# A change to a kernel

A Trainium2 kernel in Tile for eight cores. Each change is traced through the code before it is run; then its result is given, and at the end why.

## The inputs

From the reference program:

~~~python
kernel_name = 'mk_hybrid_d1_jaxref_r8_ca2995'
~~~

The reference program's inputs, by name, type and shape, before any split over the cores:

~~~text
L0_attn_a_x: bfloat16 [4, 1024, 128]
L0_attn_a_Wq: bfloat16 [128, 128]
L0_attn_a_Wk: bfloat16 [128, 128]
L0_attn_a_Wv: bfloat16 [128, 128]
L0_attn_a_Wo: bfloat16 [128, 128]
L0_attn_b_Wq: bfloat16 [128, 128]
L0_attn_b_bq: bfloat16 [128]
L0_attn_b_Wk: bfloat16 [128, 128]
L0_attn_b_bk: bfloat16 [128]
L0_attn_b_Wv: bfloat16 [128, 128]
L0_attn_b_bv: bfloat16 [128]
L0_attn_b_Wa: bfloat16 [16, 128]
L0_attn_b_ba: bfloat16 [16]
L0_attn_b_Wb: bfloat16 [16, 128]
L0_attn_b_bb: bfloat16 [16]
L0_attn_b_conv_q: bfloat16 [128, 1, 4]
L0_attn_b_conv_k: bfloat16 [128, 1, 4]
L0_attn_b_conv_v: bfloat16 [128, 1, 4]
L0_attn_b_Wo: bfloat16 [128, 128]
L0_attn_b_bo: bfloat16 [128]
L0_ffn_gate_w: bfloat16 [128, 8]
L0_ffn_w1: bfloat16 [8, 128, 256]
L0_ffn_w2: bfloat16 [8, 256, 128]
L0_ffn_w3: bfloat16 [8, 128, 256]
~~~

## The kernel

This version passes the check below. Parts that the changes do not touch are left out, as marked.

~~~python
import contextlib
import numpy as np
import ml_dtypes
import concourse.bass as bass
import concourse.tile as tile
from concourse import mybir
BF = mybir.dt.bfloat16
F32 = mybir.dt.float32
FP = mybir.dt.float16
ACT = mybir.ActivationFunctionType
OP = mybir.AluOpType
AX = mybir.AxisListType
def input_shard_spec():
    return {"L0_attn_a_x": (("core_a", "core_b"), None, None)}
def _pack(d, dt):
    offs, cols, o = {}, [], 0
    for k, v in d.items():
        offs[k] = (o, v.shape[1])
        cols.append(v)
        o += v.shape[1]
    return np.concatenate(cols, 1).astype(dt), offs
def _constants():
    bf = {"ident": np.eye(128)}
    cb = np.zeros((128, 512))
    for h in range(16):
        g, j = divmod(h, 4)
        cb[h * 8:h * 8 + 8, g * 128 + j * 32:g * 128 + j * 32 + 8] = np.eye(8) - 0.125
    bf["cb"] = cb
    bmq = np.zeros((128, 128))
    bmk = np.zeros((128, 128))
    selc = np.zeros((128, 4))
    for j in range(4):
        bmq[32 * j:32 * j + 8, 32 * j + 8:32 * j + 10] = 1.0
        bmk[32 * j:32 * j + 8, 32 * j + 8] = 1.0
        selc[32 * j + 8, j] = 1.0
    bf["bmq"] = bmq
    bf["bmk"] = bmk
    bf["selc"] = selc
    bf["bo"] = np.kron(np.eye(16), np.ones((8, 8)))
    bf["j8z"] = np.concatenate([np.tile(np.eye(8), (16, 1)), np.zeros((128, 8))], 1)
# ... lines 41 to 46 left out
    f = {"ident": np.eye(128), "j8": np.tile(np.eye(8), (16, 1)),
         "mhalf": np.full((128, 8), -0.5), "half": np.full((128, 8), 0.5), "ee": np.full((128, 8), np.e)}
    km = np.zeros((128, 128))
    qv = np.zeros((128, 1))
    kv = np.zeros((128, 1))
    for j in range(4):
        km[32 * j + 8, 32 * j + 9] = -1.0
        km[32 * j + 8, 32 * j + 10] = -3.5
        qv[32 * j + 10] = 1.0
        kv[32 * j + 9] = -3.5
        kv[32 * j + 10] = 88.0
    f.update(km=km, qvec=qv, kvec=kv)
    core = np.zeros((8, 128, 32), np.float32)
    for r in range(8):
        core[r, :, r ^ 1] = float(r & 1)
        core[r, :, 8 + (r ^ 1)] = float(1 - (r & 1))
    return _pack(bf, ml_dtypes.bfloat16) + _pack(f, np.float32) + (core.reshape(1024, 32), se.astype(ml_dtypes.bfloat16))
def kernel(tc, ins, outs):
    nc = tc.nc
    V, S, G, T = nc.vector, nc.scalar, nc.gpsimd, nc.tensor
# ... lines 67 to 71 left out
    EPS = 1e-5
# ... lines 73 to 75 left out
    cp = es.enter_context(tc.tile_pool(name="const", bufs=1))
    wp = es.enter_context(tc.tile_pool(name="work", bufs=1))
    sp = es.enter_context(tc.tile_pool(name="small", bufs=4))
    x = [wp.tile([128, 4, 128], BF, name="x%d" % i) for i in range(2)]
# ... lines 80 to 82 left out
    cst = cp.tile([128, blob.shape[1]], BF, name="cst")
    wa = [cp.tile([128, 128], BF, name="wa%d" % i) for i in range(4)]
    S.dma_start(out=wa[0][:], in_=ins["L0_attn_a_Wq"][:, :])
    S.dma_start(out=cst[:], in_=cb_d[:, :])
    S.dma_start(out=wa[1][:], in_=ins["L0_attn_a_Wk"][:, :])
    cstf = cp.tile([128, fblob.shape[1]], F32, name="cstf")
    S.dma_start(out=cstf[:], in_=fb_d[:, :])
    S.dma_start(out=wa[2][:], in_=ins["L0_attn_a_Wv"][:, :])
    S.dma_start(out=wa[3][:], in_=ins["L0_attn_a_Wo"][:, :])
    def C(k):
        o, n = offs[k]
        return cst[:, o:o + n]
    def CF(k):
        o, n = foffs[k]
        return cstf[:, o:o + n]
    vv = wp.tile([128, 8, 16, 32], FP, name="vv")
    G.memset(vv[:], 1.0)
    Q = nc.sync
    gw = cp.tile([128, 8], BF, name="gw")
    Q.dma_start(out=gw[:], in_=ins["L0_ffn_gate_w"][:, :])
    w1 = cp.tile([128, 8, 256], BF, name="w1")
    w3 = cp.tile([128, 8, 256], BF, name="w3")
    w2 = cp.tile([128, 8, 2, 128], BF, name="w2")
# ... lines 106 to 108 left out
    sele = cp.tile([8, 1024], BF, name="sele")
    Q.dma_start(out=sele[:], in_=se_d[:, :])
    ctab = cp.tile([128, 32], F32, name="ctab")
    Q.dma_start(out=ctab[:], in_=core_d[bass.ds(pid * 128, 128), :])
    wb = cp.tile([128, 4, 128], BF, name="wb")
    for i, k in enumerate(("Wq", "Wk", "Wv", "Wo")):
        Q.dma_start(out=wb[:, i, :], in_=ins["L0_attn_b_" + k][:, :])
    wab = cp.tile([16, 2, 128], BF, name="wab")
    Q.dma_start(out=wab[:, 0, :], in_=ins["L0_attn_b_Wa"][:, :])
    Q.dma_start(out=wab[:, 1, :], in_=ins["L0_attn_b_Wb"][:, :])
    bias_bf = cp.tile([128, 16], BF, name="bias_bf")
# ... lines 120 to 123 left out
    gbias = cp.tile([16, 2], BF, name="gbias")
    Q.dma_start(out=gbias[:, 0:1], in_=ins["L0_attn_b_ba"][:].unsqueeze(1))
    Q.dma_start(out=gbias[:, 1:2], in_=ins["L0_attn_b_bb"][:].unsqueeze(1))
    borow = cp.tile([1, 128], BF, name="borow")
    Q.dma_start(out=borow[:], in_=ins["L0_attn_b_bo"][:].unsqueeze(0))
    ident = C("ident")
    idt = cp.tile([128, 128], FP, name="idt")
    identh = idt[:]
    nident = cp.tile([128, 128], BF, name="nident")
    ones = cp.tile([128, 128], BF, name="ones")
    G.memset(ones[:], 1.0)
    def layernorm(srcs, dsts, tag, mid=None):
        n = len(srcs)
        mv = sp.tile([128, n, 2], F32, name="mv", tag="mv" + tag, bufs=1)
        for k in range(n):
            st = sp.tile([128, 6], F32, name="bst", tag="bst")
            V.bn_stats(out=st[:], in_=srcs[k])
            V.bn_aggr(out=mv[:, k, :], in_=st[:])
        rs = sp.tile([128, n], F32, name="rs", tag="rs" + tag, bufs=1)
        V.tensor_scalar(out=rs[:], in0=mv[:, :, 1], scalar1=EPS, scalar2=None, op0=OP.add)
        G.tensor_tensor(out=rs[:], in0=rs[:], in1=CF("mhalf")[:, 0:n], op=OP.pow)
        if mid:
            mid()
        for k in range(n):
            V.tensor_scalar(out=dsts[k], in0=srcs[k], scalar1=mv[:, k, 0:1], scalar2=rs[:, k:k + 1],
                            op0=OP.subtract, op1=OP.mult)
    x1 = wp.tile([128, 4, 128], F32, name="x1")
    x2 = wp.tile([128, 4, 128], F32, name="x2")
    wbT = cp.tile([128, 3, 128], BF, name="wbT")
    woT = cp.tile([128, 128], BF, name="woT")
    gateT = cp.tile([128, 2, 128], BF, name="gateT")
    bias = cp.tile([128, 16], F32, name="bias")
    gb = cp.tile([128, 2], F32, name="gb")
    dconv = cp.tile([128, 12, 128], BF, name="dconv")
    be8 = cp.tile([128, 8, 128], BF, name="be8")
    xn = [wp.tile([128, 4, 128], FP, name="xn%d" % i) for i in range(2)]
    xnT = [wp.tile([128, 512], FP, name="xnT%d" % i) for i in range(2)]
    wqT = wp.tile([128, 512], FP, name="wqT")
    wkT = wp.tile([128, 512], FP, name="wkT")
    wvT = wp.tile([128, 128], BF, name="wvT")
    qT = [wp.tile([128, 512], FP, name="qT%d" % g) for g in range(4)]
    kT = [wp.tile([128, 1024], FP, name="kT%d" % g) for g in range(4)]
    wopad = wp.tile([128, 4, 4, 32], BF, name="wopad")
    wopT = wp.tile([128, 4, 128], BF, name="wopT")
    G.memset(wopad[:], 0.0)
    G.tensor_copy(out=wopad[:, :, :, 16:24], in_=wa[3][:].rearrange("p (g j d) -> p g j d", g=4, j=4))
    G.tensor_copy(out=wopad[:, :, :, 0:8], in_=wa[3][:].rearrange("p (g j d) -> p g j d", g=4, j=4))
    oT = wp.tile([128, 4, 512], FP, name="oT")
    recs = wp.tile([128, 4, 16], F32, name="recs")
    with tc.tile_pool(name="attA", bufs=1) as ap, tc.psum_pool(name="psA", bufs=1) as pp, \
            tc.manual_schedule(engines={mybir.EngineType.PE, mybir.EngineType.Activation, mybir.EngineType.DVE}):
        def misc(shape, dt=F32, name="ms"):
            return pp.tile(shape, dt, name=name, tag="ms", bufs=1)
        def pkt():
            return pp.tile([128, 2, 512], F32, name="pk", tag="pk", bufs=1)
        def trans(i, eng):
            pt = pp.tile([128, 4, 128], FP, name="ptr", tag="sc", bufs=2)
            for k in range(4):
                T.transpose(pt[:, k, :], xn[i][:, k, :], identh)
            if eng is S:
                S.copy(out=xnT[i][:], in_=pt[:])
            else:
                V.tensor_copy(out=xnT[i][:], in_=pt[:])
        layernorm([x[0][:, k, :] for k in range(4)], [xn[0][:, k, :] for k in range(4)], "a0", mid=lambda: V.tensor_copy(out=idt[:], in_=ident))
        ps = misc([128, 512])
        T.matmul(ps[:], lhsT=wa[0][:], rhs=C("cb"), start=True, stop=True)
        S.copy(out=wqT[:], in_=ps[:])
        pk = pkt()
        T.matmul(pk[:, 0, :], lhsT=wa[1][:], rhs=C("cb"), start=True, stop=True)
        S.copy(out=wkT[:], in_=pk[:, 0, :])
        T.matmul(pk[:, 1, 0:128], lhsT=wa[2][:], rhs=ident, start=True, stop=True)
        S.copy(out=wvT[:], in_=pk[:, 1, 0:128])
        trans(0, S)
        layernorm([x[1][:, k, :] for k in range(4)], [xn[1][:, k, :] for k in range(4)], "a1")
        trans(1, V)
        def kbias(g, km):
            pv = misc([128, 1])
            T.matmul(pv[:], lhsT=CF("km"), rhs=km, start=True, stop=True)
            kb = ap.tile([128, 1], F32, name="kb", tag="kb", bufs=2)
            V.tensor_tensor(out=kb[:], in0=pv[:], in1=CF("kvec"), op=OP.add)
            return kb
        def project0():
            r7 = float(1.0 / np.sqrt(7.0))
            sq = ap.tile([128, 3, 512], FP, name="sq", tag="sq", bufs=2)
            km = ap.tile([128, 3], F32, name="km0")
            pk = pkt()
            ps = misc([128, 512])
            for i in range(2):
                T.matmul(pk[:, i, :], lhsT=wkT[:, 0:128], rhs=xnT[i][:], start=True, stop=True)
                S.activation(out=sq[:, 1 + i, :], in_=pk[:, i, :], func=ACT.Square, scale=r7)
            T.matmul(ps[:], lhsT=wqT[:, 0:128], rhs=xnT[0][:], start=True, stop=True)
            S.activation(out=sq[:, 0, :], in_=ps[:], func=ACT.Square, scale=r7)
            for i in range(2):
                T.matmul(pk[:, i, :], lhsT=C("bmk"), rhs=sq[:, 1 + i, :], start=False, stop=True, skip_group_check=True)
                V.tensor_reduce(out=km[:, i:i + 1], in_=pk[:, i, :], op=OP.max, axis=AX.X)
            V.tensor_tensor(out=km[:, 2:3], in0=km[:, 0:1], in1=km[:, 1:2], op=OP.max)
            T.matmul(ps[:], lhsT=C("bmq"), rhs=sq[:, 0, :], start=False, stop=True, skip_group_check=True)
            S.activation(out=qT[0][:], in_=ps[:], func=ACT.Identity, bias=CF("qvec"))
            kb = kbias(0, km[:, 2:3])
            V.tensor_scalar(out=kT[0][:, 0:256], in0=pk[:, 0, 0:256], scalar1=kb[:], scalar2=None, op0=OP.add)
            V.tensor_scalar(out=kT[0][:, 256:512], in0=pk[:, 0, 256:512], scalar1=kb[:], scalar2=None, op0=OP.add)
            return lambda: V.tensor_scalar(out=kT[0][:, 512:1024], in0=pk[:, 1, :], scalar1=kb[:], scalar2=None, op0=OP.add)
        def project(g):
            ps = misc([128, 512])
            T.matmul(ps[:], lhsT=wqT[:, g * 128:(g + 1) * 128], rhs=xnT[0][:], start=True, stop=True)
            pk = pkt()
            for i in range(2):
                T.matmul(pk[:, i, :], lhsT=wkT[:, g * 128:(g + 1) * 128], rhs=xnT[i][:], start=True, stop=True)
            sq = ap.tile([128, 3, 512], FP, name="sq", tag="sq", bufs=2)
            s7 = ap.tile([128, 3, 512], FP, name="s7", tag="s7", bufs=2)
            V.tensor_scalar(out=s7[:, 0, :], in0=ps[:], scalar1=float(1.0 / 7.0), scalar2=None, op0=OP.mult)
            V.tensor_tensor(out=sq[:, 0, :], in0=ps[:], in1=s7[:, 0, :], op=OP.mult)
            yield
            V.tensor_scalar(out=s7[:, 1:3, :], in0=pk[:], scalar1=float(1.0 / 7.0), scalar2=None, op0=OP.mult)
            V.tensor_tensor(out=sq[:, 1:3, :], in0=pk[:], in1=s7[:, 1:3, :], op=OP.mult)
            yield
            T.matmul(ps[:], lhsT=C("bmq"), rhs=sq[:, 0, :], start=False, stop=True, skip_group_check=True)
            V.tensor_scalar(out=qT[g][:], in0=ps[:], scalar1=CF("qvec"), scalar2=None, op0=OP.add)
            yield
            yield
            for i in range(2):
                T.matmul(pk[:, i, :], lhsT=C("bmk"), rhs=sq[:, 1 + i, :], start=False, stop=True, skip_group_check=True)
            km = ap.tile([128, 1], F32, name="km", tag="km", bufs=2)
            V.tensor_reduce(out=km[:], in_=pk[:].rearrange("p a b -> p (a b)"), op=OP.max, axis=AX.X)
            yield
            yield
            kb = kbias(g, km[:])
            V.tensor_scalar(out=kT[g][:], in0=pk[:].rearrange("p a b -> p (a b)"), scalar1=kb[:], scalar2=None, op0=OP.add)
        def values(i):
            ps = misc([128, 512])
            for kt in range(4):
                T.matmul(ps[:, kt * 128:(kt + 1) * 128], lhsT=xnT[i][:, kt * 128:(kt + 1) * 128], rhs=wvT[:], start=True, stop=True)
            pv = ps[:].rearrange("p (t h d) -> p t h d", t=4, d=8)
            V.tensor_copy(out=vv[:, 4 * i:4 * i + 4, :, 0:8], in_=pv)
            V.tensor_tensor(out=vv[:, 4 * i:4 * i + 4, :, 16:24], in0=pv, in1=vv[:, 4 * i:4 * i + 4, :, 0:8], op=OP.subtract)
            yield
        def prep_wo():
            ps = misc([128, 4, 128])
            for g in range(4):
                T.matmul(ps[:, g, :], lhsT=wopad[:, g, :, :], rhs=ident, start=True, stop=True)
            V.tensor_copy(out=wopT[:], in_=ps[:])
            yield
        def prep_b():
            ps = misc([128, 4, 128])
            for i in range(4):
                T.matmul(ps[:, i, :], lhsT=wb[:, i, :], rhs=ident, start=True, stop=True)
            V.tensor_copy(out=wbT[:], in_=ps[:, 0:3, :])
            V.tensor_copy(out=woT[:], in_=ps[:, 3, :])
            yield
            ps = misc([128, 512])
            for i in range(2):
                T.matmul(ps[:, i * 128:(i + 1) * 128], lhsT=wab[:, i, :], rhs=C("rep")[0:16, :], start=True, stop=True)
            T.matmul(ps[:, 256:258], lhsT=C("rep")[0:16, :], rhs=gbias[:], start=True, stop=True)
            V.tensor_copy(out=gateT[:], in_=ps[:, 0:256].rearrange("p (a b) -> p a b", a=2))
            V.tensor_copy(out=gb[:], in_=ps[:, 256:258])
            V.tensor_scalar(out=nident[:], in0=ident, scalar1=-1.0, scalar2=None, op0=OP.mult)
            yield
        CH = 2
        units = [(g, kt, j) for g in range(4) for kt in range(8) for j in range(4)]
        av = {}
        done = []
        def finish_group(g):
            asb = ap.tile([128, 512], FP, name="asb", tag="asb", bufs=2)
            V.tensor_scalar(out=asb[:], in0=av[g][:], scalar1=float(2.0 ** -10), scalar2=None, op0=OP.mult)
            yield
            pd = misc([128, 4, 4])
            for k in range(4):
                T.matmul(pd[:, k, :], lhsT=asb[:, k * 128:(k + 1) * 128], rhs=C("selc"), start=True, stop=True)
            V.reciprocal(out=recs[:, g, :], in_=pd[:].rearrange("p a b -> p (a b)"))
            rh = ap.tile([128, 16, 2], BF, name="rh", tag="rh", bufs=2)
            V.tensor_copy(out=rh[:, :, 0], in_=recs[:, g, :])
            V.tensor_tensor(out=rh[:, :, 1], in0=recs[:, g, :], in1=rh[:, :, 0], op=OP.subtract)
            rx = ap.tile([128, 2, 16, 32], BF, name="rx", tag="rx", bufs=2)
            for i in range(2):
                V.tensor_copy(out=rx[:, i], in_=rh[:, :, i].unsqueeze(2).to_broadcast([128, 16, 32]))
            yield
            yield
            pr = misc([128, 4, 128])
            for k in range(4):
                for i in range(2):
                    T.matmul(pr[:, k, :], lhsT=rx[:, i, 4 * k:4 * k + 4, :].rearrange("p a b -> p (a b)"), rhs=ident,
                             start=(i == 0), stop=(i == 1))
            V.tensor_tensor(out=oT[:, g, :], in0=asb[:], in1=pr[:].rearrange("p a b -> p (a b)"), op=OP.mult)
            yield
        def flush(items):
            for (g, kt, j, pt, idx) in items:
                if (kt, j) == (0, 0):
                    av[g] = pp.tile([128, 512], F32, name="av", tag="av", bufs=1)
                T.matmul(av[g][32 * j:32 * j + 32, :], lhsT=vv[:, kt, 4 * g + j, :], rhs=pt[:, idx, :],
                         start=(kt == 0), stop=(kt == 7), tile_position=(0, 32 * j))
                if (kt, j) == (7, 3):
                    done.append(g)
        late = project0()
        bg = []
        def step():
            while bg:
                try:
                    next(bg[0])
                    return
                except StopIteration:
                    bg.pop(0)
        def late_k():
            late()
            yield
        bg += [late_k(), values(0), values(1), project(1), prep_wo(), project(2), prep_b(), project(3)]
        pending = []
        for ci, c0 in enumerate(range(0, len(units), CH)):
            us = units[c0:c0 + CH]
            ps = pp.tile([128, CH, 512], F32, name="sc", tag="sc", bufs=2)
            for idx, (g, kt, j) in enumerate(us):
                T.matmul(ps[:, idx, :], lhsT=kT[g][32 * j:32 * j + 32, kt * 128:(kt + 1) * 128],
                         rhs=qT[g][32 * j:32 * j + 32, :], start=True, stop=True, tile_position=(32 * j, 0))
            pt = ap.tile([128, CH, 512], FP, name="pt", tag="pt", bufs=7)
            S.activation(out=pt[:, 0:len(us), :], in_=ps[:, 0:len(us), :], func=ACT.Exp, scale=0.125)
            pending += [(g, kt, j, pt, idx) for idx, (g, kt, j) in enumerate(us)]
            if ci % 2 == 1 and len(pending) >= 8:
                flush(pending[:4])
                pending = pending[4:]
            if done:
                bg.insert(1 if bg and ci % 16 not in (1, 3) else 0, finish_group(done.pop(0)))
            step()
        while pending:
            flush(pending[:4])
            pending = pending[4:]
        while bg:
            step()
        for _ in finish_group(3):
            pass
        po = misc([128, 4, 128])
        for k in range(4):
            for g in range(4):
                T.matmul(po[:, k, :], lhsT=oT[:, g, k * 128:(k + 1) * 128], rhs=wopT[:, g, :], start=(g == 0), stop=(g == 3))
        V.tensor_tensor(out=x1[:], in0=po[:], in1=x[0][:], op=OP.add)
    G.tensor_copy(out=bias[:, 0:3], in_=bias_bf[:, 0:3])
    G.tensor_copy(out=bias[:, 4:16], in_=bias_bf[:, 4:16])
    for i in range(12):
        G.tensor_scalar(out=dconv[:, i, :], in0=ident, scalar1=bias[:, 4 + i:5 + i], scalar2=1.0, op0=OP.mult, op1=OP.mult)
    for e in range(8):
        G.tensor_scalar(out=be8[:, e, :], in0=C("bo"), scalar1=CF("j8")[:, e:e + 1], scalar2=1.0, op0=OP.mult, op1=OP.mult)
    gwf = cp.tile([128, 8], F32, name="gwf")
    G.tensor_copy(out=gwf[:], in_=gw[:])
    m2 = [cp.tile([128, 4, 8], F32, name="m2_%d" % i) for i in range(2)]
    for m in m2:
        G.memset(m[:], -3.0e38)
    def ffn(xi, write, tag, m2):
        with tc.tile_pool(name="ffn" + tag, bufs=1) as ap, tc.psum_pool(name="psF" + tag, bufs=1) as pp:
            def misc(shape, dt=F32):
                return pp.tile(shape, dt, name="ms", tag="ms", bufs=1)
            xf = ap.tile([128, 4, 128], F32, name="xf")
            layernorm([xi[:, k, :] for k in range(4)], [xf[:, k, :] for k in range(4)], "f" + tag)
            xfT = ap.tile([128, 512], F32, name="xfT")
            xbT = ap.tile([128, 512], FP, name="xbT")
            xr = ap.tile([128, 2, 8, 256], FP, name="xr")
            pt = misc([128, 4, 128])
            for k in range(4):
                T.transpose(pt[:, k, :], xf[:, k, :], CF("ident"))
            V.tensor_copy(out=xfT[:], in_=pt[:])
            S.copy(out=xbT[:], in_=pt[:])
            pl = misc([128, 4, 8])
            for k in range(4):
                T.matmul(pl[:, k, :], lhsT=xfT[:, k * 128:(k + 1) * 128], rhs=gwf[:], start=True, stop=True)
            lg = ap.tile([128, 4, 8], F32, name="lg")
# ... lines 386 to 388 left out
            def up(n):
                hf, e = units[n]
                pa = pp.tile([128, 2, 256], F32, name="pa", tag="pa", bufs=2)
                for f in range(2):
                    T.matmul(pa[:, f, :], lhsT=w1[:, e, f * 128:(f + 1) * 128], rhs=xbT[:, hf * 256:(hf + 1) * 256], start=True, stop=True)
                sa = ap.tile([128, 2, 256], BF, name="sa", tag="sa", bufs=6)
                S.activation(out=sa[:], in_=pa[:], func=ACT.Silu)
                sas[n] = sa
            for n in range(4):
                up(n)
            m8 = ap.tile([128, 4, 8], F32, name="m8")
            rp = ap.tile([128, 4, 8], F32, name="rp")
            for k in range(4):
                V.max(out=m8[:, k, :], in_=lg[:, k, :])
            d = ap.tile([128, 4], F32, name="d")
            V.tensor_tensor(out=d[:], in0=m8[:, :, 1], in1=m8[:, :, 0], op=OP.subtract)
            ww = ap.tile([128, 4], F32, name="ww")
            G.tensor_tensor(out=ww[:], in0=CF("ee")[:, 0:4], in1=d[:], op=OP.pow)
            V.tensor_copy(out=m2[:, :, 0:2], in_=m8[:, :, 0:2])
            for k in range(4):
                V.match_replace(out=rp[:, k, :], in_to_replace=m2[:, k, :], in_values=lg[:, k, :], imm_value=-1.0e30)
            is1 = ap.tile([128, 4, 8], F32, name="is1")
            V.tensor_tensor(out=is1[:], in0=lg[:], in1=m8[:, :, 0:1].to_broadcast([128, 4, 8]), op=OP.is_equal)
            sl = ap.tile([128, 4, 8], F32, name="sl")
            V.tensor_scalar(out=sl[:], in0=rp[:], scalar1=-1.0e29, scalar2=None, op0=OP.is_lt)
            gg = ap.tile([128, 3, 4], F32, name="gg")
            V.tensor_scalar(out=gg[:, 2, :], in0=ww[:], scalar1=1.0, scalar2=None, op0=OP.add)
            V.reciprocal(out=gg[:, 0, :], in_=gg[:, 2, :])
            V.tensor_tensor(out=gg[:, 1, :], in0=gg[:, 0, :], in1=ww[:], op=OP.mult)
            V.tensor_tensor(out=gg[:, 2, :], in0=gg[:, 0, :], in1=gg[:, 1, :], op=OP.subtract)
            V.tensor_tensor(out=is1[:], in0=is1[:], in1=gg[:, 2, :].unsqueeze(2).to_broadcast([128, 4, 8]), op=OP.mult)
            V.tensor_tensor(out=is1[:], in0=is1[:], in1=gg[:, 1, :].unsqueeze(2).to_broadcast([128, 4, 8]), op=OP.add)
            rt = ap.tile([128, 4, 8], FP, name="rt")
            V.tensor_tensor(out=rt[:], in0=is1[:], in1=sl[:], op=OP.mult)
# ... lines 423 to 425 left out
            rtT = ap.tile([8, 512], FP, name="rtT")
            V.tensor_copy(out=rtT[:], in_=prt[:])
            def route(n):
                hf, e = units[n]
                pb = pp.tile([128, 2, 256], F32, name="pb", tag="pb", bufs=4)
                for i in range(2):
                    T.matmul(pb[:, i, :], lhsT=sele[:, (e + i) * 128:(e + i + 1) * 128], rhs=rtT[:, hf * 256:(hf + 1) * 256], start=True, stop=True)
                xs = xbT[:, hf * 256:(hf + 1) * 256].unsqueeze(1).to_broadcast([128, 2, 256])
                if n % 4 == 0:
                    V.tensor_tensor(out=xr[:, hf, e:e + 2, :], in0=xs, in1=pb[:], op=OP.mult)
                else:
                    rb = ap.tile([128, 2, 256], FP, name="rb", tag="rb", bufs=2)
                    S.copy(out=rb[:], in_=pb[:])
                    V.tensor_tensor(out=xr[:, hf, e:e + 2, :], in0=xs, in1=rb[:], op=OP.mult)
            route(0)
            route(2)
            py = pp.tile([128, 4, 128], F32, name="py", tag="py")
            hs = {}
            def down(n):
                hf, e = units[n]
                h = hs.pop(n)
                for k in range(2):
                    for f in range(2):
                        T.matmul(py[:, 2 * hf + k, :], lhsT=h[:, f, k * 128:(k + 1) * 128], rhs=w2[:, e, f, :],
                                 start=(e == 0 and f == 0 and k == 0 and hf == 0), stop=(e == 7 and f == 1), skip_group_check=True)
                if e == 7:
                    write(hf, py[:, 2 * hf:2 * hf + 2, :])
            for n, (hf, e) in enumerate(units):
                pb = pp.tile([128, 2, 256], F32, name="pb", tag="pb", bufs=4)
                for f in range(2):
                    T.matmul(pb[:, f, :], lhsT=w3[:, e, f * 128:(f + 1) * 128], rhs=xr[:, hf, e, :], start=True, stop=True)
                h = ap.tile([128, 2, 256], BF, name="h", tag="h", bufs=3)
                V.tensor_tensor(out=h[:], in0=sas.pop(n)[:], in1=pb[:], op=OP.mult)
                hs[n] = h
                if n + 4 < 16:
# ... lines 461 to 466 left out
    def w1out(hf, py):
        V.tensor_tensor(out=x2[:, 2 * hf:2 * hf + 2, :], in0=py, in1=x1[:, 2 * hf:2 * hf + 2, :], op=OP.add)
    ffn(x1, w1out, "1", m2[0])
    x3 = wp.tile([128, 4, 128], F32, name="x3")
    CC, NT, SG, J = 8, 64, 8, 8
    with tc.tile_pool(name="attB", bufs=1) as ap, tc.psum_pool(name="psB", bufs=1) as pp:
        def pj(shape=[128, 512], dt=F32):
            return pp.tile(shape, dt, name="pj", tag="pj", bufs=3)
        def pc(shape, dt=F32):
            return pp.tile(shape, dt, name="pc", tag="pc", bufs=2)
        def tcv(t):
            return t.rearrange("p (t c) -> p t c", t=CC)
        xb = ap.tile([128, 4, 128], FP, name="xb")
        layernorm([x2[:, k, :] for k in range(4)], [xb[:, k, :] for k in range(4)], "b")
        xbT = ap.tile([128, 512], FP, name="xbTb")
        edge = ap.tile([128, 4], FP, name="edge")
        halo = ap.tile([128, 8, 4], FP, name="halo")
        u = [ap.tile([128, 515], BF, name="u%d" % i) for i in range(3)]
        qkr = [ap.tile([128, CC, NT], F32, name="qkr%d" % i) for i in range(2)]
        qkv = [ap.tile([128, CC, NT], FP if i < 2 else BF, name="qkv%d" % i) for i in range(3)]
        aT = ap.tile([128, CC, NT], F32, name="aT")
        bT = ap.tile([128, CC, NT], F32, name="bT")
        hx = ap.tile([128, 4], FP, name="hx")
# ... lines 490 to 492 left out
        V.tensor_copy(out=edge[:, 0:2], in_=pt[:, 3, 126:128])
        V.tensor_copy(out=edge[:, 2:4], in_=pt[:, 0, 0:2])
# ... lines 495 to 498 left out
        V.tensor_copy(out=xbT[:], in_=pt[:])
        for i in (1, 0, 2):
            ps = pj()
            T.matmul(ps[:], lhsT=wbT[:, i, :], rhs=xbT[:], start=True, stop=True)
            S.activation(out=u[i][:, 2:514], in_=ps[:], func=ACT.Silu, bias=bias[:, i:i + 1])
        flags = ap.tile([128, 2], F32, name="flags")
        V.tensor_reduce(out=flags[:], in_=ctab[:, 0:16].rearrange("p (a b) -> p a b", a=2), op=OP.add, axis=AX.X)
        hp = ap.tile([128, 4, 8], F32, name="hp")
        for i in range(2):
            V.tensor_tensor(out=hp[:, 2 * i:2 * i + 2, :], in0=halo[:, :, 2 * i:2 * i + 2].rearrange("p r f -> p f r"),
                            in1=ctab[:, 8 * i:8 * i + 8].unsqueeze(1).to_broadcast([128, 2, 8]), op=OP.mult)
        hs = ap.tile([128, 4], F32, name="hs")
        V.tensor_reduce(out=hs[:], in_=hp[:], op=OP.add, axis=AX.X)
        V.tensor_copy(out=hx[:], in_=hs[:])
        ph = pc([128, 3, 4])
        hu = ap.tile([128, 3, 4], F32, name="hu")
        for i in (1, 0, 2):
            T.matmul(ph[:, i, :], lhsT=wbT[:, i, :], rhs=hx[:], start=True, stop=True)
            S.activation(out=hu[:, i, :], in_=ph[:, i, :], func=ACT.Silu, bias=bias[:, i:i + 1])
            V.tensor_scalar(out=u[i][:, 0:2], in0=hu[:, i, 0:2], scalar1=flags[:, 0:1], scalar2=None, op0=OP.mult)
            V.tensor_scalar(out=u[i][:, 514:515], in0=hu[:, i, 2:3], scalar1=flags[:, 1:2], scalar2=None, op0=OP.mult)
        for i in (1, 0, 2):
            ps = pj()
            for t in range(4):
                T.matmul(ps[:], lhsT=dconv[:, 4 * i + t, :], rhs=u[i][:, t:t + 512], start=(t == 0), stop=(t == 3))
            S.activation(out=(qkr[i] if i < 2 else qkv[i])[:].rearrange("p t c -> p c t"), in_=ps[:].rearrange("p (c t) -> p c t", t=CC), func=ACT.Silu)
        for i, dst in ((0, aT), (1, bT)):
            ps = pj()
            T.matmul(ps[:], lhsT=gateT[:, i, :], rhs=xbT[:], start=True, stop=True)
            S.activation(out=dst[:].rearrange("p t c -> p c t"), in_=ps[:].rearrange("p (c t) -> p c t", t=CC),
                         func=ACT.Sigmoid, bias=gb[:, i:i + 1])
        nrm = ap.tile([128, 2, 4], F32, name="nrm")
        pn = pc([128, 2, 4])
        for i in (1, 0):
            sq = ap.tile([128, 512], BF, name="sqb", tag="sqb", bufs=2)
            r = qkr[i][:].rearrange("p t c -> p (t c)")
            V.tensor_tensor(out=sq[:], in0=r, in1=r, op=OP.mult)
            for k in range(4):
                T.matmul(pn[:, i, k:k + 1], lhsT=sq[:, k * 128:(k + 1) * 128], rhs=ones[:, 0:1], start=True, stop=True)
        V.tensor_copy(out=nrm[:], in_=pn[:])
        n8 = nrm[:].rearrange("p a b -> p (a b)")
        G.tensor_tensor(out=n8, in0=n8, in1=CF("half"), op=OP.pow)
        V.tensor_scalar(out=n8, in0=n8, scalar1=1e-6, scalar2=None, op0=OP.add)
        V.reciprocal(out=n8, in_=n8)
        for i in (1, 0):
            ps = pj([128, 4, 128])
            for k in range(4):
                T.matmul(ps[:, k, :], lhsT=nrm[:, i, k:k + 1].to_broadcast([128, 128]), rhs=CF("ident"), start=True, stop=True)
            V.tensor_tensor(out=qkv[i][:].rearrange("p t c -> p (t c)"), in0=qkr[i][:].rearrange("p t c -> p (t c)"),
                            in1=ps[:].rearrange("p a b -> p (a b)"), op=OP.mult)
# ... lines 549 to 552 left out
        dec = ap.tile([128, CC * 576], F32, name="dec")
        def decv(o):
            return dec[:, (CC - 1 - o) * 512:(CC - 1 - o) * 512 + (CC - o) * NT]
        G.tensor_copy(out=decv(0), in_=b2)
        for o in range(1, CC):
            G.tensor_tensor(out=decv(o), in0=a2[:, o * NT:], in1=decv(o - 1)[:, 0:(CC - o) * NT], op=OP.mult)
        gam = ap.tile([128, 512], F32, name="gam")
        V.tensor_copy(out=gam[:, 0:NT], in_=a2[:, 0:NT])
        for t in range(1, CC):
            V.tensor_tensor(out=gam[:, t * NT:(t + 1) * NT], in0=gam[:, (t - 1) * NT:t * NT], in1=a2[:, t * NT:(t + 1) * NT], op=OP.mult)
        A = ap.tile([128, CC, 512], FP, name="A")
        X = [ap.tile([128, CC, NT], F32, name="X%d" % i) for i in range(2)]
        DKK = ap.tile([128, CC, 512], FP, name="DKK")
        QB = ap.tile([128, 8, 512], FP, name="QB")
        for o in range(1, CC):
            n = (CC - o) * NT
            pr = ap.tile([128, 512], FP, name="pr", tag="pr", bufs=4)
# ... lines 570 to 573 left out
        for d in range(8):
            ps = pj()
            T.matmul(ps[:], lhsT=be8[:, d, :], rhs=q, start=True, stop=True)
            S.copy(out=QB[:, d, :], in_=ps[:])
        V.tensor_tensor(out=X[1][:], in0=tcv(gam[:]), in1=qkv[1][:], op=OP.mult)
        S.copy(out=X[0][:], in_=qkv[2][:])
        DK = ap.tile([128, CC, NT], FP, name="DK")
        V.tensor_tensor(out=DK[:], in0=dec[:].rearrange("p (t x) -> p t x", x=576)[:, :, 0:NT], in1=qkv[1][:], op=OP.mult)
# ... lines 582 to 584 left out
        t1 = ap.tile([128, NT, 8], F32, name="t1")
        G.tensor_tensor(out=t1[:], in0=CF("j8").unsqueeze(1).to_broadcast([128, NT, 8]),
                        in1=gam[:, 7 * NT:].unsqueeze(2).to_broadcast([128, NT, 8]), op=OP.mult)
        def subst(w):
            for i in range(CC - 1):
                n = CC - 1 - i
                tmp = ap.tile([128, CC - 1, NT], F32, name="tmp", tag="tmp", bufs=2)
                V.tensor_tensor(out=tmp[:, 0:n], in0=A[:, 1:CC - i, i * NT:(i + 1) * NT],
                                in1=X[w][:, i:i + 1].to_broadcast([128, n, NT]), op=OP.mult)
                V.tensor_tensor(out=X[w][:, i + 1:], in0=X[w][:, i + 1:], in1=tmp[:, 0:n], op=OP.subtract)
        W = ap.tile([128, CC, NT], FP, name="W")
        TV = ap.tile([128, CC, NT], BF, name="TV")
        MM = ap.tile([128, J, SG, 8], BF, name="MM")
        NN = ap.tile([128, J, SG, 16], BF, name="NN")
        G.memset(NN[:], 0.0)
        def outer(lhs, other, dt, write):
            acc = pp.tile([128, NT, 8], F32, name="pacc", tag="pacc", bufs=2)
            pms = []
            for e in range(8):
                ps = pj()
                T.matmul(ps[:], lhsT=be8[:, e, :], rhs=lhs, start=True, stop=True)
                if e % 2 == 0:
                    pm = ap.tile([128, 2, CC, NT], dt, name="pm", tag="pm", bufs=3)
                    pms.append(pm)
                if e in (1, 4, 6):
                    V.tensor_tensor(out=pm[:, e % 2], in0=tcv(ps[:]), in1=other, op=OP.mult)
                else:
                    eb = ap.tile([128, 512], dt, name="eb", tag="eb", bufs=3)
                    S.copy(out=eb[:], in_=ps[:])
                    V.tensor_tensor(out=pm[:, e % 2], in0=tcv(eb[:]), in1=other, op=OP.mult)
                if e % 2 == 1:
                    for t in range(CC):
                        T.matmul(acc[:, :, e - 1:e + 1].rearrange("p c e -> p e c"), lhsT=ident, rhs=pm[:, :, t, :], start=(e == 1 and t == 0), stop=(t == 7), skip_group_check=True)
            write(acc)
        subst(1)
        V.tensor_copy(out=W[:], in_=X[1][:])
# ... lines 621 to 624 left out
        V.tensor_copy(out=TV[:], in_=X[0][:])
        EM = [ap.tile([128, SG, 128], BF, name="EM%d" % j) for j in range(J)]
        def expand(dst, src):
            V.tensor_tensor(out=dst.rearrange("p s (h e) -> p s h e", e=8), in0=src.unsqueeze(2).to_broadcast([128, SG, 16, 8]),
                            in1=C("bo").rearrange("p (h e) -> p h e", e=8).unsqueeze(1).to_broadcast([128, SG, 16, 8]), op=OP.mult)
        outer(TV[:].rearrange("p t c -> p (t c)"), DK[:], BF,
              lambda acc: V.tensor_copy(out=NN[:, :, :, 8:16].rearrange("p j s e -> p s j e"), in_=acc[:].rearrange("p (s j) e -> p s j e", s=SG)))
        PS = ap.tile([128, 2, SG, 16], BF, name="PS")
# ... lines 633 to 643 left out
        EPt = ap.tile([128, SG, 128], BF, name="EPt")
        EP = ap.tile([128, SG, 128], BF, name="EP")
        expand(EPt[:], Pend[:, :, 0:8])
        Ssg = ap.tile([128, SG + 1, 8], BF, name="Ssg")
# ... lines 648 to 656 left out
        po = pp.tile([128, 512], F32, name="po", tag="po", bufs=1)
        TV2 = TV[:].rearrange("p t c -> p (t c)")
        W2 = W[:].rearrange("p t c -> p (t c)")
        def offset_out(o, a, b, idm, start, stop):
            n = (CC - o) * NT
            pr = ap.tile([128, 512], BF, name="pr2", tag="pr", bufs=4)
            V.tensor_tensor(out=pr[:, 0:n], in0=a[:, o * NT:], in1=b[:, 0:n], op=OP.mult)
            ps = pj()
            T.matmul(ps[:, 0:n], lhsT=C("bo"), rhs=pr[:, 0:n], start=True, stop=True)
            ob = ap.tile([128, 512], BF, name="ob", tag="ob", bufs=3)
            V.tensor_tensor(out=ob[:, 0:n], in0=ps[:, 0:n], in1=DKK[:, o, 0:n], op=OP.mult)
            T.matmul(po[:, o * NT:], lhsT=idm, rhs=ob[:, 0:n], start=start, stop=stop, skip_group_check=True)
        def seg_chain(n, work):
            for s in range(n):
                ps = pc([128, 8])
                T.matmul(ps[:], lhsT=ident, rhs=Pend[:, s, 8:16], start=True, stop=False, skip_group_check=True)
                T.matmul(ps[:], lhsT=EP[:, s, :], rhs=Ssg[:, s, :], start=False, stop=True, skip_group_check=True)
                S.copy(out=Ssg[:, s + 1, :], in_=ps[:])
                if work and s in work:
                    work[s]()
        lw = {s: (lambda o=s: offset_out(o, q, TV2, ident, o == 0, False)) for s in range(4)}
        seg_chain(SG, lw)
        rec = ap.tile([128, 8, 8], BF, name="rec")
# ... lines 680 to 685 left out
        rpx = ap.tile([128, 8, 8], F32, name="rpx")
        V.tensor_tensor(out=rpx[:], in0=rec[:].rearrange("p r f -> p f r"), in1=ctab[:, 0:8].unsqueeze(1).to_broadcast([128, 8, 8]), op=OP.mult)
        s0 = ap.tile([128, 8], F32, name="s0")
        V.tensor_reduce(out=s0[:], in_=rpx[:], op=OP.add, axis=AX.X)
        V.tensor_copy(out=Ssg[:, 0, :], in_=s0[:])
        seg_chain(SG - 1, {0: lambda: offset_out(6, q, TV2, ident, False, False), 1: lambda: offset_out(7, q, TV2, ident, False, False)})
        St = [ap.tile([128, SG, 8], BF, name="St%d" % j) for j in range(J)]
        Sall = ap.tile([128, 8, J, SG], BF, name="Sall")
        z = ap.tile([128, CC, NT], BF, name="z")
        zp = ap.tile([128, 8, CC, NT], BF, name="zp")
# ... lines 696 to 705 left out
        pz = pp.tile([128, 512], F32, name="pz", tag="pacc", bufs=2)
# ... lines 707 to 710 left out
        S.copy(out=z[:].rearrange("p t c -> p (t c)"), in_=pz[:])
        zg = ap.tile([128, 512], BF, name="zg")
        z2 = z[:].rearrange("p t c -> p (t c)")
        V.tensor_tensor(out=zg[:], in0=pz[:], in1=gam[:], op=OP.mult)
# ... lines 715 to 717 left out
        OT = ap.tile([128, 512], BF, name="OT")
        V.tensor_copy(out=OT[:].rearrange("p (c t) -> p t c", t=CC), in_=tcv(po[:]))
        pf = pp.tile([128, 4, 128], F32, name="pf", tag="pacc", bufs=2)
# ... lines 721 to 723 left out
        V.tensor_tensor(out=x3[:], in0=pf[:], in1=x2[:], op=OP.add)
    mine = wp.tile([128, 4, 128], BF, name="mine")
    every = [wp.tile([128, 8, 256], BF, name="every%d" % i) for i in range(2)]
    of = outs[0][:, :, :].rearrange("b s e -> (b s) e").rearrange("(r k p) e -> p r k e", p=128, k=4)
    def w2out(hf, py):
        m = mine[:, 2 * hf:2 * hf + 2, :]
        V.tensor_tensor(out=m, in0=py, in1=x3[:, 2 * hf:2 * hf + 2, :], op=OP.add)
        with tc.collective(replica_groups=[list(range(8))], shared_outs=[every[hf][:]], sems=1) as cc:
            (rv,) = cc.sems
            cc.remote_dma_broadcast_einops(every[hf][:], m.rearrange("p a b -> p (a b)"), remote_sem=rv, repeat="R p f -> S p R f")
            cc.wait_inc(rv, 16, acquire=[every[hf][:]])
        ev = every[hf][:].rearrange("p r (k e) -> p r k e", k=2)
        nc.sync.dma_start(out=of[:, :, 2 * hf, :], in_=ev[:, :, 0, :])
        (S if hf else nc.sync).dma_start(out=of[:, :, 2 * hf + 1, :], in_=ev[:, :, 1, :])
# ... lines 738 to 740 left out
~~~

## The check

Each version is built for the chip and then run in the instruction-level simulator with its race detector on. The run must end, and the outputs must be finite and agree with the reference within bounds. A version can fail by a data race, a semaphore race, a deadlock, NaN or inf, wrong values, a read of memory that it has not written, or a refusal by the build. The simulator fills memory that was never written with NaN and refuses most reads of bytes that still belong to an earlier tile. Tile gives a tile its slot at its first write; tiles of one tag take their slots in the order in which the code first writes them, while other ready work may be reordered; a deadlock over slots is found when the kernel is built. The race detector takes semaphore waits and drains, with what follows from them, as order. Queue order serves between TensorE's matmuls and transposes, except in the row-tile case below; on another engine it does not order a compute instruction's write after an earlier compute instruction's read, whatever the distance. It also counts as data races, when nothing orders them, two engines on one PSUM bank and 32-partition quadrant, reads included; two matmuls from different row tiles of one tiling mode into one bank and quadrant; and two Pool instructions in which different Q7 cores both read or both write the same 16 partitions, the cores being counted from each operand's start partition. A wait on an engine's compute instruction covers its earlier compute instructions. Most reads of SBUF or PSUM bytes last written under another tensor's name are refused, padding included.

## Change 1, to the kernel above

~~~diff
--- before.py
+++ after.py
@@ -132,6 +132,22 @@
     nident = cp.tile([128, 128], BF, name="nident")
     ones = cp.tile([128, 128], BF, name="ones")
     G.memset(ones[:], 1.0)
+    def ln_stats(srcs, tag):
+        n = len(srcs)
+        mv = sp.tile([128, n, 2], F32, name="mv", tag="mv" + tag, bufs=1)
+        st = sp.tile([128, n, 6], F32, name="bst", tag="bst" + tag, bufs=1)
+        for k in range(n):
+            V.bn_stats(out=st[:, k, :], in_=srcs[k])
+        for k in range(n):
+            V.bn_aggr(out=mv[:, k, :], in_=st[:, k, :])
+        rs = sp.tile([128, n], F32, name="rs", tag="rs" + tag, bufs=1)
+        V.tensor_scalar(out=rs[:], in0=mv[:, :, 1], scalar1=EPS, scalar2=None, op0=OP.add)
+        G.tensor_tensor(out=rs[:], in0=rs[:], in1=CF("mhalf")[:, 0:n], op=OP.pow)
+        return mv, rs
+    def ln_apply(mv, rs, srcs, dsts):
+        for k in range(len(srcs)):
+            V.tensor_scalar(out=dsts[k], in0=srcs[k], scalar1=mv[:, k, 0:1], scalar2=rs[:, k:k + 1],
+                            op0=OP.subtract, op1=OP.mult)
     def layernorm(srcs, dsts, tag, mid=None):
         n = len(srcs)
         mv = sp.tile([128, n, 2], F32, name="mv", tag="mv" + tag, bufs=1)
@@ -165,13 +181,10 @@
     kT = [wp.tile([128, 1024], FP, name="kT%d" % g) for g in range(4)]
     wopad = wp.tile([128, 4, 4, 32], BF, name="wopad")
     wopT = wp.tile([128, 4, 128], BF, name="wopT")
-    G.memset(wopad[:], 0.0)
-    G.tensor_copy(out=wopad[:, :, :, 16:24], in_=wa[3][:].rearrange("p (g j d) -> p g j d", g=4, j=4))
-    G.tensor_copy(out=wopad[:, :, :, 0:8], in_=wa[3][:].rearrange("p (g j d) -> p g j d", g=4, j=4))
     oT = wp.tile([128, 4, 512], FP, name="oT")
     recs = wp.tile([128, 4, 16], F32, name="recs")
     with tc.tile_pool(name="attA", bufs=1) as ap, tc.psum_pool(name="psA", bufs=1) as pp, \
-            tc.manual_schedule(engines={mybir.EngineType.PE, mybir.EngineType.Activation, mybir.EngineType.DVE}):
+            tc.manual_schedule(engines={mybir.EngineType.PE, mybir.EngineType.Activation, mybir.EngineType.DVE, mybir.EngineType.Pool}):
         def misc(shape, dt=F32, name="ms"):
             return pp.tile(shape, dt, name=name, tag="ms", bufs=1)
         def pkt():
@@ -184,18 +197,26 @@
                 S.copy(out=xnT[i][:], in_=pt[:])
             else:
                 V.tensor_copy(out=xnT[i][:], in_=pt[:])
-        layernorm([x[0][:, k, :] for k in range(4)], [xn[0][:, k, :] for k in range(4)], "a0", mid=lambda: V.tensor_copy(out=idt[:], in_=ident))
+        lnf = []
+        for i in range(2):
+            xs = [x[i][:, k, :] for k in range(4)]
+            lnf.append(ln_stats(xs, "a%d" % i) + (xs, [xn[i][:, k, :] for k in range(4)]))
+            if i == 0:
+                V.tensor_copy(out=idt[:], in_=ident)
+        ln_apply(*lnf[0])
         ps = misc([128, 512])
-        T.matmul(ps[:], lhsT=wa[0][:], rhs=C("cb"), start=True, stop=True)
-        S.copy(out=wqT[:], in_=ps[:])
+        T.matmul(ps[:], lhsT=wa[1][:], rhs=C("cb"), start=True, stop=True)
+        S.copy(out=wkT[:], in_=ps[:])
         pk = pkt()
-        T.matmul(pk[:, 0, :], lhsT=wa[1][:], rhs=C("cb"), start=True, stop=True)
-        S.copy(out=wkT[:], in_=pk[:, 0, :])
+        T.matmul(pk[:, 0, :], lhsT=wa[0][:], rhs=C("cb"), start=True, stop=True)
+        S.copy(out=wqT[:], in_=pk[:, 0, :])
         T.matmul(pk[:, 1, 0:128], lhsT=wa[2][:], rhs=ident, start=True, stop=True)
         S.copy(out=wvT[:], in_=pk[:, 1, 0:128])
         trans(0, S)
-        layernorm([x[1][:, k, :] for k in range(4)], [xn[1][:, k, :] for k in range(4)], "a1")
-        trans(1, V)
+        ln_apply(*lnf[1])
+        G.memset(wopad[:], 0.0)
+        G.tensor_copy(out=wopad[:, :, :, 16:24], in_=wa[3][:].rearrange("p (g j d) -> p g j d", g=4, j=4))
+        G.tensor_copy(out=wopad[:, :, :, 0:8], in_=wa[3][:].rearrange("p (g j d) -> p g j d", g=4, j=4))
         def kbias(g, km):
             pv = misc([128, 1])
             T.matmul(pv[:], lhsT=CF("km"), rhs=km, start=True, stop=True)
@@ -208,17 +229,20 @@
             km = ap.tile([128, 3], F32, name="km0")
             pk = pkt()
             ps = misc([128, 512])
-            for i in range(2):
-                T.matmul(pk[:, i, :], lhsT=wkT[:, 0:128], rhs=xnT[i][:], start=True, stop=True)
-                S.activation(out=sq[:, 1 + i, :], in_=pk[:, i, :], func=ACT.Square, scale=r7)
+            T.matmul(pk[:, 0, :], lhsT=wkT[:, 0:128], rhs=xnT[0][:], start=True, stop=True)
+            S.activation(out=sq[:, 1, :], in_=pk[:, 0, :], func=ACT.Square, scale=r7)
             T.matmul(ps[:], lhsT=wqT[:, 0:128], rhs=xnT[0][:], start=True, stop=True)
             S.activation(out=sq[:, 0, :], in_=ps[:], func=ACT.Square, scale=r7)
-            for i in range(2):
-                T.matmul(pk[:, i, :], lhsT=C("bmk"), rhs=sq[:, 1 + i, :], start=False, stop=True, skip_group_check=True)
-                V.tensor_reduce(out=km[:, i:i + 1], in_=pk[:, i, :], op=OP.max, axis=AX.X)
-            V.tensor_tensor(out=km[:, 2:3], in0=km[:, 0:1], in1=km[:, 1:2], op=OP.max)
+            trans(1, V)
+            T.matmul(pk[:, 1, :], lhsT=wkT[:, 0:128], rhs=xnT[1][:], start=True, stop=True)
+            S.activation(out=sq[:, 2, :], in_=pk[:, 1, :], func=ACT.Square, scale=r7)
+            T.matmul(pk[:, 0, :], lhsT=C("bmk"), rhs=sq[:, 1, :], start=False, stop=True, skip_group_check=True)
+            V.tensor_reduce(out=km[:, 0:1], in_=pk[:, 0, :], op=OP.max, axis=AX.X)
             T.matmul(ps[:], lhsT=C("bmq"), rhs=sq[:, 0, :], start=False, stop=True, skip_group_check=True)
             S.activation(out=qT[0][:], in_=ps[:], func=ACT.Identity, bias=CF("qvec"))
+            T.matmul(pk[:, 1, :], lhsT=C("bmk"), rhs=sq[:, 2, :], start=False, stop=True, skip_group_check=True)
+            V.tensor_reduce(out=km[:, 1:2], in_=pk[:, 1, :], op=OP.max, axis=AX.X)
+            V.tensor_tensor(out=km[:, 2:3], in0=km[:, 0:1], in1=km[:, 1:2], op=OP.max)
             kb = kbias(0, km[:, 2:3])
             V.tensor_scalar(out=kT[0][:, 0:256], in0=pk[:, 0, 0:256], scalar1=kb[:], scalar2=None, op0=OP.add)
             V.tensor_scalar(out=kT[0][:, 256:512], in0=pk[:, 0, 256:512], scalar1=kb[:], scalar2=None, op0=OP.add)
@@ -234,6 +258,7 @@
             V.tensor_scalar(out=s7[:, 0, :], in0=ps[:], scalar1=float(1.0 / 7.0), scalar2=None, op0=OP.mult)
             V.tensor_tensor(out=sq[:, 0, :], in0=ps[:], in1=s7[:, 0, :], op=OP.mult)
             yield
+            yield
             V.tensor_scalar(out=s7[:, 1:3, :], in0=pk[:], scalar1=float(1.0 / 7.0), scalar2=None, op0=OP.mult)
             V.tensor_tensor(out=sq[:, 1:3, :], in0=pk[:], in1=s7[:, 1:3, :], op=OP.mult)
             yield
@@ -249,6 +274,8 @@
             yield
             kb = kbias(g, km[:])
             V.tensor_scalar(out=kT[g][:], in0=pk[:].rearrange("p a b -> p (a b)"), scalar1=kb[:], scalar2=None, op0=OP.add)
+            projected.add(g)
+            yield
         def values(i):
             ps = misc([128, 512])
             for kt in range(4):
@@ -257,11 +284,13 @@
             V.tensor_copy(out=vv[:, 4 * i:4 * i + 4, :, 0:8], in_=pv)
             V.tensor_tensor(out=vv[:, 4 * i:4 * i + 4, :, 16:24], in0=pv, in1=vv[:, 4 * i:4 * i + 4, :, 0:8], op=OP.subtract)
             yield
+            yield
         def prep_wo():
             ps = misc([128, 4, 128])
             for g in range(4):
                 T.matmul(ps[:, g, :], lhsT=wopad[:, g, :, :], rhs=ident, start=True, stop=True)
             V.tensor_copy(out=wopT[:], in_=ps[:])
+            yield
             yield
         def prep_b():
             ps = misc([128, 4, 128])
@@ -269,6 +298,7 @@
                 T.matmul(ps[:, i, :], lhsT=wb[:, i, :], rhs=ident, start=True, stop=True)
             V.tensor_copy(out=wbT[:], in_=ps[:, 0:3, :])
             V.tensor_copy(out=woT[:], in_=ps[:, 3, :])
+            yield
             yield
             ps = misc([128, 512])
             for i in range(2):
@@ -315,20 +345,28 @@
                     done.append(g)
         late = project0()
         bg = []
+        started = []
         def step():
             while bg:
                 try:
                     next(bg[0])
+                    started[:] = [1]
                     return
                 except StopIteration:
                     bg.pop(0)
+                    started.clear()
         def late_k():
             late()
             yield
-        bg += [late_k(), values(0), values(1), project(1), prep_wo(), project(2), prep_b(), project(3)]
+        plan = {0: [late_k(), values(0), values(1), project(1)], 1: [project(2), prep_wo()], 2: [project(3)], 3: [prep_b()]}
+        projected = {0}
         pending = []
         for ci, c0 in enumerate(range(0, len(units), CH)):
             us = units[c0:c0 + CH]
+            if ci % 16 == 0:
+                bg += plan[ci // 16]
+            while us[0][0] not in projected:
+                step()
             ps = pp.tile([128, CH, 512], F32, name="sc", tag="sc", bufs=2)
             for idx, (g, kt, j) in enumerate(us):
                 T.matmul(ps[:, idx, :], lhsT=kT[g][32 * j:32 * j + 32, kt * 128:(kt + 1) * 128],
@@ -340,7 +378,7 @@
                 flush(pending[:4])
                 pending = pending[4:]
             if done:
-                bg.insert(1 if bg and ci % 16 not in (1, 3) else 0, finish_group(done.pop(0)))
+                bg.insert(1 if started else 0, finish_group(done.pop(0)))
             step()
         while pending:
             flush(pending[:4])
~~~

### Trace

**Step 1, inventory in diff order.**
- `ln_stats` / `ln_apply`: `layernorm` split in two. New SBUF tiles `mv`, `bst`, `rs`, with tags "mva0", "bsta0", "rsa0" and the a1 set, one buffer each.
- The `wopad` memset and its two copies move inside the `attA` block.
- Pool joins `manual_schedule`, beside PE, Activation and DVE.
- Both statistics passes precede the first apply; `idt` is copied between them.
- The weight products swap tiles: Wk into the "ms" tile, Wq into `pk[:, 0, :]`.
- `project0`: `trans(1, V)` moves in, and the x[1] half is delayed.
- Extra yields in `project`, `values`, `prep_wo`, `prep_b`; `projected.add(g)` added.
- Scheduler: `started` and `plan` are new, there is a catch-up loop on `projected`, and `finish_group` is inserted by `1 if started else 0`. This touches the order of first writes and reads on tags "ms", "pk", "av" and "sc".

**Step 2, statistics split.** Could a tile be read before it is written? `V.bn_stats(out=st[:, k, :], ...)` runs for k = 0..3, then `bn_aggr` reads each `st[:, k, :]`. `rs` comes from `mv[:, :, 1]`, then the Pool `pow` rewrites it in place. `ln_apply(*lnf[0])` unpacks (mv, rs, xs, dsts), which matches the signature. The a0 and a1 tags are separate, so both sets stay live together. Operands are SBUF throughout, which Pool may use. `idt` is written before the transposes in `trans(0, S)`. Nothing is missing here.

**Step 3, Pool order.** Pool's traced order inside the block is pow a0, pow a1, memset `wopad`, two copies. Each pow depends only on DVE statistics, and those precede `ln_apply`. The copies need only `wa[3]`. The reader is `prep_wo`, traced much later. No cycle arises from Pool.

**Step 4, weight products and `project0`.** `wkT` comes from `wa[1]` and `wqT` from `wa[0]`, each copied under its own name. The first `pk` tile has its last reader at `S.copy(out=wvT[:], ...)`, before `project0` takes the next. `trans(1, V)` takes an "sc" slot (two buffers) and holds neither "ms" nor "pk". Does `start=False` still accumulate? `pk[:, 0, :]` and `pk[:, 1, :]` are 512 fp32 each, one 2 KiB bank each, and each had its own `start=True` matmul over the whole bank. By the Trainium skill's PSUM page, that clears and sets only its own bank's bits, so the later matmul adds. `ps` has its last reader at `qT[0]`, before `kbias` takes "ms". Closed.

**Step 5, can another generator take "ms" while `project` holds it?** `project` keeps `ps` from its first segment to the `qT[g]` write, and `pk` to the `kT[g]` write. An insertion at index 0 in between would put `pd` of `finish_group` into "ms" too early. `step` sets `started[:] = [1]` upon a yield and clears it upon a pop, so a generator under way stays at the head: `bg.insert(1 if started else 0, ...)`. That hazard is removed.

**Step 6, but what does waiting behind the head cost tag "av"?** The tile is `av[g] = pp.tile(..., tag="av", bufs=1)`, first written by the matmul of unit (g, 0, 0). Its last reader is the first segment of `finish_group`: `V.tensor_scalar(out=asb[:], in0=av[g][:], ...)`. With one slot, the first matmul into `av[1]` must wait until that read of `av[0]` is done.

Flush times: two units are added per trip, and a flush of four happens at odd ci with eight pending.
- ci = 1: pending 4, no flush.
- ci = 3: units 0–3 flushed.
- ci = 17: units 28–31, so `done` = [0].
- ci = 19: units 32–35, so `av[1]` is first written.

**Step 7, steps by hand.** `project` now has these segments: A (ps, pk, sq0), y1, y2, B (sq 1:3), y3, C (bmq, qT), y4, y5, D (bmk, km), y6, y7, E (kbias, kT, add), y8.
- ci 0: `late_k`. ci 1, 2: `values(0)`. ci 3, 4: `values(1)`.
- ci 5..12: `project(1)` y1..y8. ci 13: it is popped, `bg` is empty, `started` cleared. ci 14, 15: nothing.
- ci 16: `bg += plan[1]`, that is [project(2), prep_wo]. Group 1 is in `projected`, so no catch-up. `step` runs segment A; `started` is set.
- ci 17: `done` is nonempty and `started` true, so `bg` = [project(2), finish_group(0), prep_wo]. `step` gives y2.
- ci 18: segment B.
- ci 19: flush traces the four first matmuls into `av[1]`; then `step` traces segment C.
- ci 21: segment D. ci 23: segment E, y8.
- ci 24: project(2) is popped, and only now is the `asb` read of `av[0]` traced.

**Step 8, does the order close a cycle?** PE and DVE are both in `manual_schedule`, so each issues in traced order. On PE, the first `av[1]` matmul (ci 19) comes before `C("bmq")` of segment C (ci 19), `C("bmk")` of D and `kbias` of E. On DVE, `qT[2]` (C), `km` (D) and `kT[2]` (E) come before `asb` (ci 24). The chain is:
- `av[1]` matmul waits for release of `av[0]`, hence for `asb`;
- `asb` stands on DVE behind `qT[2]`;
- `qT[2]` reads `ps` after the bmq matmul;
- the bmq matmul stands on PE behind the `av[1]` matmul.

That is a cycle, and no data value affects it. The removed condition `ci % 16 not in (1, 3)` gave index 0 at ci = 17, so `asb` was traced at ci 17, before ci 19; the new test lost that.

**Step 9, remaining places.** Group 1 finishes at ci 33 with project(3) begun at ci 32, so the same pattern would recur. The catch-up loop ends: `project(1)` finishes at ci 12, `project(2)` at ci 23. The final `finish_group(3)` follows an emptied `bg`. No earlier failure turned up: the statistics, weight swap and `project0` reorder all hold. The omitted lines do not touch the "av" tag as printed.

**Step 10, weighing.** One fault stands: the single "av" slot is wanted by PE at ci 19, while its release is traced on DVE at ci 24 behind work needing later PE instructions. With both engines held in traced order it is certain, and a slot deadlock is found when the kernel is built, before any simulation. The forecast is a deadlock.

Verdict before the run: it deadlocks (chance of passing: 4 in 100).

### Result

The version deadlocked.

~~~text
concourse.bass_interp.DeadlockException: Deadlock detected!
Tile av_457 (needed by I-458, InstMatmult from kernel.py::342) is waiting for a slot of tag 'av' (without tag= or offset=, a tile's tag is its name) of pool 'psA' (bufs=1); all of that tag's slots are held by av_304.
If the tiles on a line above must be live at the same time, raise bufs= for their tag or give some of them another tag.
Core 0, ins I-459, InstMatmult from kernel.py::342 deadlocked waiting for instruction I-458, InstMatmult from kernel.py::342 to start in instruction I-459
Core 0, ins I-460, InstMatmult from kernel.py::342 deadlocked waiting for instruction I-458, InstMatmult from kernel.py::342 to start in instruction I-460
Core 0, ins I-462, InstMatmult from kernel.py::265 deadlocked waiting for instruction I-461, InstMatmult from kernel.py::342 to start in instruction I-462
Core 0, ins I-463, InstTensorScalarPtr from kernel.py::266 deadlocked waiting for instruction I-462, InstMatmult from kernel.py::265 to complete in instruction I-463
Core 0, ins I-465, InstMatmult from kernel.py::372 deadlocked waiting for instruction I-462, InstMatmult from kernel.py::265 to start in instruction I-465
Core 0, ins I-466, InstMatmult from kernel.py::372 deadlocked waiting for instruction I-465, InstMatmult from concourse/kernels
~~~

## Trying a fix

Steps 7 and 8 found this fault. I-458 is the first matmul into av[1] (av_457), and av_304 is av[0]. I-462 is segment C's bmq matmul and I-463 its qT[2] write, which stands on DVE ahead of the unprinted asb read. The message is cut at its last line.

~~~diff
--- before.py
+++ after.py
@@ -379,5 +379,7 @@
                 pending = pending[4:]
             if done:
-                bg.insert(1 if started else 0, finish_group(done.pop(0)))
+                fg = finish_group(done.pop(0))
+                next(fg)
+                bg.insert(1 if started else 0, fg)
             step()
         while pending:
~~~

The asb reads of groups 0, 1 and 2 are now traced at ci 17, 33 and 49, before the next group's first av matmul at ci 19, 35 and 51. That segment takes no "ms" tile, so it may cut into project; the rest still waits behind the head. At most two asb tiles are needed and two exist. No PSUM is added. A second fault hidden by the deadlock is the remaining risk, judged small. Chance of passing: 89 in 100.

The patched version passed the check.

The pass confirms that tracing each `asb` read in the trip that finishes its group removes the deadlock; the patched version was not run on a chip. It cures the fault. It gives up only that read's place in the queue: it now precedes the unfinished work of `project(2)`, `project(3)` and, at ci 49, `prep_b()`. Starting `project(2)` and `project(3)` a few trips later would be another way, not run. A second `av` buffer would not fit in the eight PSUM banks.

## Why change 1 failed

The deciding rule is Tile's: a slot passes to the next tile only after every access to the old one, and under `manual_schedule` an engine cannot bring that last read forward past work traced ahead of it. Before the change, `ci % 16 not in (1, 3)` was false at ci 17, so `finish_group(0)` went in at index 0 and `step()` traced its read in that trip.

On a chip. The build stops while the instructions are being ordered, so no program exists and nothing reaches a chip.

The trace in hindsight. Steps 6 to 8 decided it, and their trips hold on recount.

Step 3 is false in "Each pow depends only on DVE statistics": it also reads `CF("mhalf")`, loaded by DMA. "The copies need only `wa[3]`" is false too, since they follow `G.memset(wopad[:], 0.0)`. Step 1 lists `mv` and `rs` as new, though `layernorm` already made them under the same tags; only the `bst` tags are new. None of these affects the cycle.

Step 8 assumed that `manual_schedule` holds traced order; the waits in the message support it for PE. Step 9's recurrence at ci 33 holds by recount, but the build stopped before it could show on its own; in the patched version the read of `av[1]` is traced at ci 33, ahead of ci 35. Step 9's remark on omitted lines holds: the block that opens `psA`, the pool of the "av" tag, is printed whole.

To carry over. When background generators are requeued under a manual schedule, trace for each tag whose slots are all held the trip of the last access to the tile that must give up its slot against the trip of the next tile's first write. Check too whether work queued ahead of that access needs instructions behind that write. A tag with one slot, like "av", is the tightest case.
